# A change to a kernel

A Trainium2 kernel in raw Bass. Each change is traced through the code before it is run; then its result is given, and at the end why.

## The inputs

From the reference program:

~~~python
kernel_name = 'mk_gnn_resnorm_d4_gnn_r8_03eb74'
~~~

The reference program's inputs, by name, type and shape:

~~~text
x: float32 [1250, 1024]
src: int32 [21250]
dst: int32 [21250]
edge_type_8: int32 [21250]
L0_gnn_W: float32 [1024, 1024]
L0_gnn_b: float32 [1024]
L1_gnn_W_self0: float32 [1024, 1024]
L1_gnn_W_neigh0: float32 [1024, 1024]
L1_gnn_b0: float32 [1024]
L1_gnn_W_self1: float32 [1024, 1024]
L1_gnn_W_neigh1: float32 [1024, 1024]
L1_gnn_b1: float32 [1024]
L2_gnn_rms_w: float32 [1024]
L2_gnn_W_down: float32 [1024, 256]
L2_gnn_Wl: float32 [256, 256]
L2_gnn_Wr: float32 [256, 256]
L2_gnn_att: float32 [4, 64]
L2_gnn_W_up: float32 [256, 1024]
L3_gnn_weight: float32 [8, 1024, 1024]
L3_gnn_root: float32 [1024, 1024]
L3_gnn_bias: float32 [1024]
L3_gnn_w_gate: float32 [2048, 1024]
L3_gnn_b_gate: float32 [1024]
~~~

## The kernel

This version passes the check below. Parts that the changes do not touch are left out, as marked.

~~~python
from contextlib import ExitStack
import concourse.bass as bass
from concourse import mybir
F32 = mybir.dt.float32
F32R = mybir.dt.float32r
F16 = mybir.dt.float16
I32 = mybir.dt.int32
ALU = mybir.AluOpType
ACT = mybir.ActivationFunctionType
AX = mybir.AxisListType
N = 1250
D = 1024
NT = 10
EP = 128
ET = 167
E_LAST = 41
NREL = 8
ROWS = [128] * 9 + [98]
HW = [640, 610]
HC = [[(0, 384), (384, 256)], [(0, 384), (384, 226)]]
CH = [(0, 418), (418, 416), (834, 416)]
TPAD = 1280
RPAD = 10240
LN_EPS = 1e-5
RMS_EPS = 1e-6
NEG = -3.0e38
XS = 1024.0
KB = 1024
# ... lines 29 to 35 stand in the diff
NFR = 5
YS = 56.0
BH = 2 * NBR
NW = 8 * (16 - BH) + 16
UP_AT = {max(2 * r - 3, 0): r for r in range(1, NBR)}
NS, NU = 11, 4
SX2 = 248
HS = 1024 * YS
NMX = 16 * (NREL - NBR)
FOLD = [range(3 * n - 3, 3 * n) if 0 < n < 9 else range(24 + 56 * (n - 9) // 11, 24 + 56 * (n - 8) // 11) if n else range(0)
        for n in range(20)]
TALL = [NT] * BH
def behind(t):
    return min(max(int((t - 6) / (4.3 * NB)), 0), LAST_B)
SPLIT2 = [behind(17.3 * (n - 2) - 10) for n in range(16)]
SPLIT_WA = [behind(17.3 * (n + 1) - 10) for n in range(16)]
SPLIT_SLAB = [behind((215, 215, 232, 232, 250, 250, 250, 250, 267, 267, 267)[q] if q < NS else
                     270 + 5.5 * sum(TALL[:(q - NS) // 8]) + 2.75 * TALL[(q - NS) // 8]
                     + 0.343 * TALL[(q - NS) // 8] * ((q - NS) % 8 + 1)) for q in range(16 * NBR)]
SPLIT_X2 = [behind(SX2)] * 4 + [behind(SX2) + 1] * 4
PIECES = [[b] if b < NMX else [] for b in range(LAST_B + 1)]
EARLY_MX = {0: ((1, 0),), 1: ((1, 1), (1, 2)), 3: ((2, 0),), 4: ((2, 1),), 5: ((2, 2),), 6: ((3, 0),), 7: ((3, 1),), 8: ((3, 2),)}
class Signal:
    counted = False
    def __init__(self, h, step=1):
        self.h, self.step, self.n, self.at, self.total = h, step, 0, {}, 0
    def tick(self, *key):
        self.n += self.step
        self.at[key] = self.n
        return self.h, self.step
    def __call__(self, *key):
        return self.h, self.at[key] if Signal.counted else self.at.get(key, 0)
    def now(self):
        return self.h, self.n
class Banks:
    def __init__(self, tiles, nothing):
        self.tiles, self.of, self.former, self.out = tiles, {}, {}, {None: (nothing, 0)}
        self.start()
# ... lines 74 to 83 left out
    def at(self, *key):
        return self.tiles[self.of.get(key, 0)]
# ... lines 86 to 92 left out
    def wait_ge(self, h, v):
        if v > self.seen.get(h, 0):
            self.seen[h] = v
            self.e.wait_ge(h, v)
# ... lines 97 to 101 left out
    reciprocal = bn_stats = bn_aggr = op
def dedupe_groups(t0, n):
    return [list(range(g, min(g + 4, t0 + n))) for g in range(t0, t0 + n, 4)]
DUP0, DUP1 = ([(ts, slice(t0, min(t0 + n, ET)) if ts[-1] == min(t0 + n, ET) - 1 else None)
               for t0 in range(0, ET, n) for ts in dedupe_groups(t0, min(n, ET - t0))] for n in (17, 34))
def program(nc, x, xt, src, dst, ety, w0, b0, ws0, wn0, bb0, ws1, wn1, bb1, rmsw, wdown, wl, wr, att, wup, wupt,
            wrel, wslab, root, bias, wgate, bgate, out):
    ctx = ExitStack()
    with ctx:
        def at(name, shape, dt, kb):
            return nc.alloc_sbuf_tensor_at(name, shape, dt, offset=BASE + int(kb * KB))
        def dram(name, shape, dt=F32):
            return nc.dram_tensor(name, shape, dt, kind="Internal").ap()
        T0 = [dram(f"T0_{i}", (TPAD, N)) for i in range(3)]
        TR = dram("TR", (RPAD, N))
        EM = dram("EM", (TPAD, N * 4))
        X1 = dram("X1", (N, D))
        X2 = dram("X2", (N, D))
        HD = dram("HD", (N, D))
        ZD = dram("ZD", (N, D))
        BD = dram("BD", (N + 1, N))
        XW = dram("XW", (2, 8, 128, N))
        WW = dram("WW", (2, 8, 128, 2, 2, 128))
        GD = dram("GD", (128, 2, N))
        XL = dram("XL", (N, 256))
        XR = dram("XR", (N, 256))
        UD = dram("UD", (NBR, N, D))
        VD = dram("VD", (NBR, 2, 128, D))
        XD = dram("XD", (2, 128, NT, D), F16)
        UP = dram("UP", (128, 2, 8, 256))
        signals = []
        def steps(name):
            s = Signal(ctx.enter_context(nc.semaphore(name)))
            signals.append(s)
            return s
        def landed(name):
            s = Signal(ctx.enter_context(nc.semaphore(name)), 16)
# ... lines 139 to 149 stand in the diff
        z_in, x2_out = [landed(f"z_in{i}") for i in range(NZ)], [landed(f"x2_out{i}") for i in range(NZ)]
        rf_in, vf_out = [landed(f"rf_in{i}") for i in range(6)], [landed(f"vf_out{i}") for i in range(3)]
        up_in, up_out = landed("up_in"), landed("up_out")
        ww_in = [[landed(f"ww_in{layer}{i}") for i in range(2)] for layer in range(2)]
        wd_in, wlr_in, xl_out, ed_out = landed("wd_in"), landed("wlr_in"), landed("xl_out"), landed("ed_out")
        w2_in, wut_in = [landed(f"w2_in{i}") for i in range(3)], landed("wut_in")
        xw_out, ww_out = [landed(f"xw_out{i}") for i in range(3)], [landed(f"ww_out{i}") for i in range(2)]
        slab_w, u_out = [landed(f"slab_w{i}") for i in range(6)], [landed(f"u_out{i}") for i in range(NU)]
        u_in, v_in, xd_out, xd_in = [landed(f"u_in{i}") for i in range(4)], landed("v_in"), landed("xd_out"), landed("xd_in")
        xd_first = [landed(f"xd_first{i}") for i in range(2)]
        rows_in, em_put = [landed(f"rows_in{i}") for i in range(NG)], landed("em_put")
        dg_in = landed("dg_in")
        em_in, cg_in = [landed(f"em_in{i}") for i in range(3)], landed("cg_in")
        wu_in, x2_in, bg_in, acc_in = landed("wu_in"), landed("x2_in"), landed("bg_in"), landed("acc_in")
        sx_in = landed("sx_in")
        ws_in, gd_out, gd_in = [landed(f"ws_in{i}") for i in range(6)], landed("gd_out"), landed("gd_in")
        tr_in, w3_in = [landed(f"tr_in{i}") for i in range(NA)], [landed(f"w3_in{i}") for i in range(3)]
        xs_in, out_put = [landed(f"xs_in{i}") for i in range(3)], [landed(f"out_put{i}") for i in range(8)]
        psum = Banks([ctx.enter_context(nc.psum_tensor(f"ps{i}", [128, 512], F32)) for i in range(8)], P.h)
        ident = at("ident", [128, 128], F32, 0)
        lmask = at("lmask", [128, 128], F32, 0.5)
        zero_w = at("zero_w", [128, N], F32, 200.46875)
        bc = at("bc", [128, D], F32, 3)
        ei = at("ei", [EP, 3, ET], I32, 7)
        cnt = at("cnt", [EP, 2, ET], F32, 9)
        adr = at("adr", [EP, 2, ET], I32, 10.375)
        cg = at("cg", [EP, ET], F32, 9)
        dg = at("dg", [128, NT], F32, 17.96875)
        ef = at("ef", [EP, 3, ET], F32, 11.75)
        key = at("key", [EP, 2, ET], F32, 13.75)
        dup = at("dup", [EP, 2, ET], F32, 15.125)
        tt = [at(f"tt{i}", [128, 256], F32, 11.75 + i) for i in range(5)]
        trash_i = at("trash_i", [128, 2], I32, 17.5)
        trash = at("trash", [128, 2], F32, 17.53125)
        onesf = at("onesf", [128, 2], F32, 17.59375)
        rw = at("rw", [128, 8], F32, 17.625)
        brel = at("brel", [128, 8], F32, 17.65625)
        bg = at("bg", [128, 8], F32, 17.6875)
        ident16 = at("ident16", [128, 128], F16, 17.71875)
        deg = at("deg", [128, 10], F32, 17.96875)
        dis = at("dis", [128, 10], F32, 18.03125)
        dinv = at("dinv", [128, 10], F32, 18.09375)
        rms = at("rms", [128, 10], F32, 18.15625)
        t10 = at("t10", [128, 10], F32, 18.21875)
        mvb = at("mvb", [128, NT, 2], F32, 18.28125)
        rsd = at("rsd", [128, NT], F32, 18.375)
        vpe = at("vpe", [128, NT], F32, 18.4375)
        nmr = at("nmr", [128, NT], F32, 18.5)
        stb = at("stb", [128, NT, 4, 6], F32, 18.5625)
        onesb = at("onesb", [128, 128], F32R, 18.5625)
        O = 19.5
        eqj = at("eqj", [EP, 8, EP], F16, O + 186.25)
        wt = at("wt", [128, 8, D], F32, O + 40)
        upt = at("upt", [128, 8, 256], F32, O + 137)
        ups = at("ups", [128, 2, 8, 256], F32R, O + 145)
        vf = [at(f"vf{i}", [128, 512], F32, O + 161 + 2 * i) for i in range(3)]
        wmean = at("wmean", [128, 256], F32, O + 167)
        rf = [at(f"rf{i}", [128, 512], F32, O + 168 + 2 * i) for i in range(6)]
        sf = [at(f"sf{i}", [128, 2, 512], F32R, O + 112 + 4 * i) for i in range(6)]
# ... lines 209 to 215 stand in the diff
        ylo = at("ylo", [128, NT, D], F32R, O + 80)
        xT = at("xT", [128, 8, N], F32, O)
        xtl = at("xtl", [128, 8, N], F32R, O)
        xth = at("xth", [128, 8, N], F32R, O + 39.25)
        am = at("am", [128, NT, N], F16, O + 78.5)
        zt = [at(f"zt{i}", [128, D], F32, kb) for i, kb in enumerate((3, 11.75, O + 128, O + 132))]
        hhi = at("hhi", [128, NT, 256], F16, O + 127.5)
        hlo = at("hlo", [128, NT, 256], F16, O + 137.5)
        wb = [at(f"wb{i}", [128, 2, 8, 256], F16, O + 147.5 + 16 * i) for i in range(2)]
        xh16 = at("xh16", [128, 8, N], F16, O + 39.25)
        xl16 = at("xl16", [128, 8, N], F16, O + 58.875)
        ww_ = [[at(f"ww{layer}{i}", [128, 8, 128], F32, O + (120, 112)[layer] + 4 * i) for i in range(2)] for layer in range(2)]
        wm = at("wm", [128, 2, 16], F32, 17)
        wl_ = at("wl_", [128, 2, 4], F32, 17.125)
        ssc = at("ssc", [128, 2, 4], F32, 17.15625)
        und = at("und", [128, 2, 2], F32, 17.1875)
        dn = at("dn", [128, 2, NT], F32, 17.21875)
        wp = [at(f"wp{i}", [128, 8, 128], F32, O + 179.5 + 4 * i) for i in range(2)]
        lt = [at(f"lt{i}", [128, D], F32, O + 163.5 + 4 * i) for i in range(NL)]
        zl = [at(f"zl{i}", [128, D], F32, kb) for i, kb in enumerate(
            (11.75, *(O + v for v in (147.5, 151.5, 155.5, 159.5, 179.5, 183.5, 103.5, 107.5)), 1))]
        neg = at("neg", [128, N], F32, O + 32)
        wd = at("wd", [128, 8, 256], F32, O)
        wlr = at("wlr", [128, 2, 2, 256], F32, O + 135.5)
        xd = at("xd", [128, 2, N], F32, O + 94.5)
        wds = at("wds", [128, 2, 8, 256], F32R, O + 111.5)
        xlx = at("xlx", [128, NT, 4, 65], F32, O + 150)
        xrn = at("xrn", [128, NT, 256], F32, O + 160.25)
        atb = at("atb", [128, 256], F32, O + 171)
        zg = at("zg", [128, 9, 256], F32, O + 102.5)
        zg9 = at("zg9", [128, 1, 256], F32, 1)
        ed = at("ed", [128, NT, 4], F32, O + 187.5)
        wraw2 = [at(f"wraw2{i}", [128, 8, 128], F32, O + 172.25 + 4 * i) for i in range(3)]
        whl2 = [at(f"whl2{i}", [128, 2, 8, 128], F32R, O + 78.5 + 8 * i) for i in range(3)]
        wus = at("wus", [128, 2, 8, 256], F32R, O + 111.5)
        xw_t = [at(f"xw_t{i}", [128, 418], F32, 1 + 1.65625 * i) for i in range(3)]
        wa_t = at("wa_t", [128, 256], F32, 6)
# ... lines 253 to 267 left out
        gl = [at(f"gl{i}", [EP, NB, 256], F32, O + 129 + NB * i) for i in range(NG)]
        gr = [at(f"gr{i}", [EP, NB, 256], F32, O + 139 + NB * i) for i in range(NG)]
        ee = at("ee", [EP, ET, 4], F32, O + 184.5)
# ... lines 271 to 312 left out
        on = [at(f"on{i}", [128, D], F32, O + 80 + 4 * i) for i in range(2)]
# ... lines 314 to 327 left out
        def tensor(pe):
# ... lines 329 to 338 left out
            def equal_keys(n, ts):
                ps = psum.take("eq", n, ts[0], n=5)
                w.wait_ge(*V("key"))
                w.wait_ge(*G("const"))
                w.wait_ge(*psum.empty("eq", n, ts[0]))
                for m, t in enumerate(ts):
                    i = pe.matmul(ps[0:EP, EP * m:EP * m + EP], key[:, n, t:t + 1].broadcast_to([EP, EP]),
                                  ident[0:EP, 0:EP], start=True, stop=True)
# ... lines 347 to 355 left out
            def fold(q):
                g, k = q // 8, q % 8
                w.wait_ge(*V("sf", q))
                for m in range(2):
                    c = slice(128 * m, 128 * m + 128)
                    if k == 0:
                        ps = psum.take("fold", g, m, b=5 + (2 * g + m) % 3)
                        w.wait_ge(*psum.empty("fold", g, m))
                    ps, t = psum.at("fold", g, m), sf[q % 6]
# ... lines 365 to 367 left out
                    if k == 7:
                        i.then_inc(*P.tick("fold", g, m))
# ... lines 370 to 380 left out
            for n in range(20):
# ... lines 382 to 384 left out
                for q in FOLD[n]:
                    fold(q)
# ... lines 387 to 538 left out
            for g in range(BH):
                tall = TALL[g]
                for m0 in (0, tall // 2):
                    for m in range(m0, m0 + tall // 2):
                        psum.take("u", g, m)
                    for k in range(8):
                        t = sl[(8 * g + k) % NS]
                        w.wait_ge(*V("slab", 8 * g + k))
                        for m in range(m0, m0 + tall // 2):
# ... lines 548 to 558 left out
                            elif m == tall - 1:
                                i.then_inc(*P.tick("slab", 8 * g + k))
                P.at["slab", 8 * g + 7] = P.at["u", g, tall - 1]
# ... lines 562 to 730 left out
                        ps = psum.take("x3", h, o, c)
                        w.wait_ge(*psum.empty("x3", h, o, c))
                        for m, i in enumerate(TILES[h][c]):
                            r = ROWS[i]
                            for q, x in enumerate((xhb, xob)):
                                ins = pe.matmul(ps[:, 128 * m:128 * m + r], x[0:r, i, 128 * o:128 * o + 128],
                                                ident16[0:r, 0:r], start=(q == 0), stop=(q == 1))
                        ins.then_inc(*P.tick("x3", h, o, c))
                    if h == 1 and 0 < o < 6:
                        turn_out(o - 1)
            for i in range(5, NT):
                turn_out(i)
        def rsqrt(dve, w, y, v, t, *key):
            w.wait_ge(*A("sqrt", *key))
            dve.reciprocal(y, y).then_inc(*V.tick())
            w.wait_ge(*V.now())
            dve.tensor_tensor(t, v, y, ALU.mult).then_inc(*V.tick())
            w.wait_ge(*V.now())
            dve.tensor_tensor(t, t, y, ALU.mult).then_inc(*V.tick())
            w.wait_ge(*V.now())
            dve.tensor_scalar(out=t, in0=t, scalar1=-0.5, scalar2=1.5, op0=ALU.mult, op1=ALU.add).then_inc(*V.tick())
            w.wait_ge(*V.now())
            dve.tensor_tensor(y, y, t, ALU.mult).then_inc(*V.tick("rsqrt", *key))
        def rstd(dve, w, stage, i0, i1):
            w.wait_ge(*V.now())
            dve.tensor_scalar(out=vpe[:, i0:i1], in0=mvb[:, i0:i1, 1], scalar1=LN_EPS, scalar2=None,
                              op0=ALU.add).then_inc(*V.tick("vpe", stage, i0))
            rsqrt(dve, w, rsd[:, i0:i1], vpe[:, i0:i1], nmr[:, i0:i1], stage, i0)
            w.wait_ge(*V.now())
            s = V.tick(stage, i0)
            for i in range(i0, i1):
                V.at[stage, i] = V.n
            dve.scalar_tensor_tensor(out=nmr[:, i0:i1], in0=mvb[:, i0:i1, 0], scalar=-1.0, in1=rsd[:, i0:i1],
                                     op0=ALU.mult, op1=ALU.mult).then_inc(*s)
        def vector(dve):
            w = Waits(dve)
            def aggregate(i, n):
                r = ROWS[i]
# ... lines 769 to 774 stand in the diff
            dve.tensor_copy(ident16[:, :], ident[:, :]).then_inc(*V.tick())
            w.wait_ge(*G("ef"))
            dve.scalar_tensor_tensor(out=key[:, 0, :], in0=ef[:, 1, :], scalar=float(N), in1=ef[:, 0, :],
                                     op0=ALU.mult, op1=ALU.add).then_inc(*V.tick())
            dve.scalar_tensor_tensor(out=key[:, 1, :], in0=ef[:, 2, :], scalar=float(N), in1=ef[:, 0, :],
                                     op0=ALU.mult, op1=ALU.add).then_inc(*V.tick())
            w.wait_ge(*V.now())
            dve.scalar_tensor_tensor(out=key[:, 1, :], in0=key[:, 1, :], scalar=float(N), in1=ef[:, 1, :],
                                     op0=ALU.mult, op1=ALU.add).then_inc(*V.tick("key"))
            eq_turn = [0]
            def equal_keys(n, ts, whole):
                w.wait_ge(*P("eq", n, ts[0]))
                w.wait_ge(*V("key"))
                ps = psum.at("eq", n, ts[0])
                for m, t in enumerate(ts):
                    pv, j = ps[0:EP, EP * m:EP * m + EP], eq_turn[0] % 8
                    eq_turn[0] += 2
                    w.wait_ge(V.h, max(V.n - 6, 0))
                    dve.tensor_scalar(out=eqj[:, j, :], in0=pv, scalar1=key[:, n, t:t + 1], scalar2=0.0, op0=ALU.is_equal,
                                      op1=ALU.add, accum_out=cnt[:, n, t:t + 1]).then_inc(*V.tick())
                    s = psum.taken_out(V, "eq", n, ts[0]) if t == ts[-1] else V.tick()
                    dve.scalar_tensor_tensor(out=eqj[:, j + 1, :], in0=pv, scalar=key[:, n, t:t + 1], in1=lmask[0:EP, 0:EP],
                                             op0=ALU.is_equal, op1=ALU.mult, accum_out=dup[:, n, t:t + 1]).then_inc(*s)
                if whole is None:
                    return
                s = whole
                w.wait_ge(*V.now())
                dve.tensor_scalar(out=dup[:, n, s], in0=dup[:, n, s], scalar1=1.0, scalar2=None, op0=ALU.min).then_inc(*V.tick())
                dve.tensor_scalar(out=ef[:, n, s], in0=key[:, n, s], scalar1=trash[0:EP, n:n + 1], scalar2=-1.0,
                                  op0=ALU.subtract, op1=ALU.mult).then_inc(*V.tick())
                w.wait_ge(*V.now())
                dve.tensor_tensor(ef[:, n, s], ef[:, n, s], dup[:, n, s], ALU.mult).then_inc(*V.tick())
                w.wait_ge(*V.now())
                dve.tensor_tensor(adr[:, n, s], ef[:, n, s], key[:, n, s], ALU.add).then_inc(*V.tick("adr", n, ts[-1]))
            def project(n):
                i, j = n // 2, n % 2
                r, c = ROWS[i], slice(512 * j, 512 * j + 512)
                w.wait_ge(*P("y", n))
                w.wait_ge(*b_in("b0"))
                dve.tensor_tensor(yraw[0:r, i, c], psum.at("y", n)[0:r, :], bc[0:r, c], ALU.add).then_inc(
                    *psum.taken_out(V, "y", n))
            def low_fold(q):
                w.wait_ge(*A("rf", q))
                dve.tensor_tensor(sf[q % 6][:, 1, :], rf[q % 6][:, :], sf[q % 6][:, 0, :].bitcast(F32), ALU.subtract).then_inc(
                    *V.tick())
                dve.tensor_reduce(out=wmx[:, q:q + 1], in_=rf[q % 6][:, :], axis=AX.X, op=ALU.max,
                                  apply_absolute_value=True).then_inc(*V.tick("sf", q))
            for ts, whole in DUP0:
                equal_keys(0, ts, whole)
            dve.memset(mvb[:, :, :], 1.0).then_inc(*V.tick())
            w.wait_ge(*P("wmean"))
            dve.tensor_scalar(out=wmean[:, :], in0=psum.at("wmean")[:, 0:256], scalar1=1.0 / D, scalar2=None,
                              op0=ALU.mult).then_inc(*psum.taken_out(V, "wmean"))
            w.wait_ge(*V.now())
            dve.tensor_tensor(upt[:, :, :], upt[:, :, :], wmean[:, None, :].broadcast_to([128, 8, 256]),
                              ALU.subtract).then_inc(*V.tick("upt"))
            more = iter(DUP1)
            for n in range(20):
                if n == 1:
                    w.wait_ge(*A("ups"))
                    dve.tensor_tensor(ups[:, 1, :, :], upt[:, :, :], ups[:, 0, :, :].bitcast(F32), ALU.subtract).then_inc(
                        *V.tick("ups"))
                for q in FOLD[n]:
                    low_fold(q)
                project(n)
                for ts, whole in [g for _, g in zip(range(3), more)]:
                    equal_keys(1, ts, whole)
            dve.tensor_copy(onesb[:, :], onesf[:, 0:1].broadcast_to([128, 128])).then_inc(*V.tick("onesb"))
            dve.memset(deg[:, :], 1.0).then_inc(*V.tick())
            w.wait_ge(*V.now())
            dve.tensor_reduce(out=smx[:, 0:NBR], in_=wmx[:, :].rearrange("p (r q) -> p r q", r=NBR), axis=AX.X,
# ... lines 846 to 857 stand in the diff
                        w.wait_ge(*f("last"))
                if k == 9:
                    for f in tr_fill:
                        w.wait_ge(*f("tr"))
                dve.scalar_tensor_tensor(out=bp[0:r, k, :], in0=s0[0:r, :], scalar=1.0, in1=s2[0:r, :], op0=ALU.mult,
                                         op1=ALU.add, accum_out=dinv[0:r, k:k + 1]).then_inc(*V.tick("slab02", k))
                w.wait_ge(*V.now())
                blk = bp[0:r, k, 128 * k:128 * k + r]
                dve.tensor_tensor(blk, blk.bitcast(F32), ident[0:r, 0:r], ALU.add).then_inc(*V.tick("bp", k))
            w.wait_ge(*V.now())
            dve.memset(dgp[:, :, :], 0.0).then_inc(*V.tick())
            w.wait_ge(*P("rowsum"))
            for i in range(NT):
                m = 0
                for c, (c0, cn) in enumerate(CH):
                    lo, hi = max(128 * i, c0), min(128 * i + ROWS[i], c0 + cn)
                    if lo < hi:
                        w.wait_ge(*V.now())
                        dve.scalar_tensor_tensor(
                            out=dgj[:, m, 0:hi - lo], in0=psum.at("rowsum", c)[:, lo - c0:hi - c0], scalar=1.0,
                            in1=ident[:, lo - 128 * i:hi - 128 * i], op0=ALU.mult, op1=ALU.mult,
                            accum_out=dgp[:, m, i:i + 1]).then_inc(*V.tick())
                        m += 1
            for c in range(3):
                psum.out["rowsum", c] = V.now()
            w.wait_ge(*V.now())
            dve.tensor_tensor(dgp[:, 0, :], dgp[:, 0, :], dgp[:, 1, :], ALU.add).then_inc(*V.tick())
            w.wait_ge(*V.now())
            dve.tensor_copy(deg[:, 0:9], dgp[:, 0, 0:9]).then_inc(*V.tick())
            dve.tensor_copy(deg[0:98, 9:10], dgp[0:98, 0, 9:10]).then_inc(*V.tick("deg"))
            rsqrt(dve, w, dis[:, :], deg[:, :], t10[:, :], "dis")
            w.wait_ge(*V("rsqrt", "dis"))
            for j in range(2):
                c = slice(512 * j, 512 * j + 512)
                for i in range(NT):
                    r = ROWS[i]
                    w.wait_ge(*A("yhi", i, j))
# ... lines 895 to 1022 left out
            def finish_inner(q, i):
# ... lines 1024 to 1026 left out
                w.wait_ge(*b_in("bb0"))
# ... lines 1028 to 1039 left out
            def finish_outer(q, i):
# ... lines 1041 to 1044 left out
                w.wait_ge(*b_in("bb1"))
# ... lines 1046 to 1063 left out
            w.wait_ge(*bd_out("bd"))
            for layer in range(2):
# ... lines 1066 to 1070 left out
                for q in range(4):
# ... lines 1072 to 1106 left out
                    for i in range(NT):
                        if layer == 0:
# ... lines 1109 to 1113 left out
                            if (q, i) == (1, 9):
                                w.wait_ge(*b_in("bb0"))
# ... lines 1116 to 1201 left out
            def low_slab(q):
                t = sl[q % NS]
                w.wait_ge(*A("slab", q))
                dve.scalar_tensor_tensor(out=t[:, 1, :], in0=sw[q % 6][:, :], scalar=sbw[:, 0, q // 16:q // 16 + 1],
                                         in1=t[:, 0, :], op0=ALU.mult, op1=ALU.subtract).then_inc(*V.tick("slab", q))
# ... lines 1207 to 1218 left out
            for b, t0 in enumerate(range(0, ET, NB)):
                a, m = b % NG, min(NB, ET - t0)
# ... lines 1221 to 1228 left out
                dve.tensor_tensor(zl_, zr_, atb[0:EP, None, :].broadcast_to([EP, m, 256]), ALU.mult).then_inc(*V.tick())
# ... lines 1230 to 1234 left out
                dve.tensor_tensor(ee[:, t0:t0 + m, :], ee[:, t0:t0 + m, :], cg[:, t0:t0 + m, None].broadcast_to([EP, m, 4]),
# ... lines 1236 to 1452 left out
            def add_to_acc(n, rel, h, o):
                for c, (o0, cn) in enumerate(HC[h]):
# ... lines 1455 to 1466 left out
                    if rel == 0:
                        w.wait_ge(*bg_in("bg"))
                        w.wait_ge(*G("root", 8 * h + o))
# ... lines 1470 to 1536 left out
            for h in range(2):
# ... lines 1538 to 1544 left out
                for o in range(8):
                    s = 8 * (16 + h - BH) + o
                    xa = xs[(8 * h + o) % 3]
                    for c, (o0, cn) in enumerate(HC[h]):
# ... lines 1549 to 1553 left out
                        w.wait_ge(*G("xs", h, o))
# ... lines 1555 to 1558 left out
                        w.wait_ge(*A("tanh", h, o, c))
                        w.wait_ge(*P("x3", h, o, c))
                        dve.scalar_tensor_tensor(out=tmp[q][:, 0:cn], in0=px[:, 0:cn], scalar=-1.0 / XS, in1=tmp[q][:, 0:cn],
                                                 op0=ALU.mult, op1=ALU.add).then_inc(*V.tick())
                        w.wait_ge(*V.now())
                        dve.tensor_tensor(zz[q][:, 0:cn], zz[q][:, 0:cn], tmp[q][:, 0:cn], ALU.mult).then_inc(*V.tick())
                        w.wait_ge(*V.now())
                        t = psum.taken_out(V, "x3", h, o, c)
                        V.at["r", h, c] = V.at["r", 16 * h + 2 * o + c] = V.n
                        dve.scalar_tensor_tensor(out=av, in0=px[:, 0:cn], scalar=2.0 / XS, in1=zz[q][:, 0:cn], op0=ALU.mult,
                                                 op1=ALU.add).then_inc(*t)
                    if s + 2 < NW:
                        low3(s + 2)
                    if h == 1 and 0 < o < 6:
                        statistics(o - 1)
                        put_out(o - 1, o)
            for i0, i1 in ((5, 8), (8, 10)):
                for i in range(i0, i1):
                    statistics(i)
                put_out(i0, i1)
        def scalar(act):
            w = Waits(act)
            def root_of(y, v, vector_step, *key):
                w.wait_ge(*vector_step)
                act.activation(y, v, ACT.Sqrt).then_inc(*A.tick("sqrt", *key))
            def copy(o, i, *key):
                return act.activation(o, i, ACT.Copy).then_inc(*A.tick(*key))
            def load_fold(q):
                if q >= 6:
                    w.wait_ge(*V("sf", q - 6))
                act.dma_start(rf[q % 6][:, :], wslab[q // 8, q % 8]).then_inc(*rf_in[q % 6].tick(q))
            def put_fold(g):
                for m in range(2):
                    n = 2 * g + m
                    w.wait_ge(*P("fold", g, m))
                    if n >= 3:
                        w.wait_ge(*vf_out[n % 3](n - 3))
                    t = psum.taken_out(A, "fold", g, m)
# ... lines 1597 to 1602 stand in the diff
            w.wait_ge(*V("upt"))
            copy(ups[:, 0, :, :], upt[:, :, :], "ups")
            w.wait_ge(*V("ups"))
            act.dma_start(UP, ups[:, :, :, :].bitcast(F32)).then_inc(*up_out.tick("up"))
            for q in range(16 * NFR):
                if q >= 6:
                    w.wait_ge(*P("sf", q - 6))
                w.wait_ge(*rf_in[q % 6](q))
                copy(sf[q % 6][:, 0, :], rf[q % 6][:, :], "rf", q)
                if q + 5 < 16 * NFR:
                    load_fold(q + 5)
                if q % 8 == 3 and q > 8:
                    put_fold(q // 8 - 1)
            put_fold(2 * NFR - 1)
            for f in vf_out:
                f.at["last",] = f.n
            root_of(dis[:, :], deg[:, :], V("deg"), "dis")
            w.wait_ge(*V("rsqrt", "dis"))
            for j in range(2):
                c = slice(512 * j, 512 * j + 512)
                for i in range(NT):
                    r = ROWS[i]
                    act.mul(yhi[0:r, i, c], yraw[0:r, i, c], dis[0:r, i:i + 1]).then_inc(*A.tick("yhi", i, j))
            def turned_rows(stage, i, split):
                r = ROWS[i]
                for h in range(2):
                    pv = four(psum.at(stage, i, h), r)
                    s = (slice(None), slice(4 * h, 4 * h + 4), slice(128 * i, 128 * i + r))
                    w.wait_ge(*P(stage, i, h))
                    if stage == "x2T":
                        copy(xth[s], pv, stage, i, h)
                    elif split:
                        if stage == "hT":
                            w.wait_ge(*V("ssc", 1))
                        act.mul(xh16[s], pv, XS if stage == "xT" else ssc[:, 1, 2:3]).then_inc(*A.tick(stage, i, h))
                    else:
                        act.activation(xT[s], pv, ACT.Copy).then_inc(*psum.taken_out(A, stage, i, h))
# ... lines 1640 to 1667 left out
            def high_weights(layer, n, q):
                for m in range(2):
                    a = w_turn[0] % 2
                    w.wait_ge(*w_in[a](w_turn[0]))
                    if m == 0:
                        if layer == 0 and q == 0:
                            w.wait_ge(*P("am", 5 if n == 0 else 7, 2))
                            w.wait_ge(*bd_out("bd"))
# ... lines 1676 to 1812 left out
            def high_slab(q):
# ... lines 1814 to 1823 left out
                else:
                    w.wait_ge(*P("slab", q - NS))
                w.wait_ge(*slab_w[q % 6](q))
                w.wait_ge(*V("sbw"))
                act.mul(sl[q % NS][:, 0, :], sw[q % 6][:, :], sbw[:, 0, q // 16:q // 16 + 1]).then_inc(*A.tick("slab", q))
# ... lines 1829 to 1881 left out
            def exponentials(i, h):
# ... lines 1883 to 1887 left out
                if h == 3:
                    w.wait_ge(*G("apart", i, h))
# ... lines 1890 to 1989 left out
            def load_g(h):
                u = HW[h]
                w.wait_ge(*G("graw", h))
# ... lines 1993 to 2064 left out
        def gpsimd(pool):
            w = Waits(pool)
            pool.memset(ei[:, :, :], 0).then_inc(*G.tick("ei"))
            pool.memset(zero_w[:, :], 0.0).then_inc(*G.tick("zero_w"))
            pool.memset(ident[:, :], 0.0).then_inc(*G.tick("ident"))
            pool.memset(lmask[:, :], 1.0).then_inc(*G.tick("lmask"))
            w.wait_ge(*G("ident"))
            pool.affine_select(out=ident[:, :], in_=ident[:, :], compare_op=ALU.not_equal, fill=1.0, base=0,
                               pattern=[[-1, 128]], channel_multiplier=1).then_inc(*G.tick())
            w.wait_ge(*G("lmask"))
            pool.affine_select(out=lmask[:, :], in_=lmask[:, :], compare_op=ALU.is_gt, fill=0.0, base=0,
                               pattern=[[-1, 128]], channel_multiplier=1).then_inc(*G.tick())
            pool.iota(trash_i[:, 0:1], pattern=[[0, 1]], base=N * N, channel_multiplier=1).then_inc(*G.tick())
            pool.iota(trash_i[:, 1:2], pattern=[[0, 1]], base=NREL * N * N, channel_multiplier=1).then_inc(*G.tick())
            pool.memset(onesf[:, :], 1.0).then_inc(*G.tick("const"))
            w.wait_ge(*V("ef"))
            for n, v in ((1, N), (2, NREL)):
                pool.affine_select(out=ef[:, n, :], in_=ef[:, n, :], compare_op=ALU.is_gt, fill=float(v),
                                   base=ET * (EP - 1) + E_LAST, pattern=[[-1, ET]], channel_multiplier=-ET).then_inc(
                    *G.tick("ef"))
# ... lines 2085 to 2089 left out
            for t, n in enumerate(ORDER):
                if n == 0:
                    w.wait_ge(*t0_fill0("t0"))
# ... lines 2093 to 2096 left out
                w.wait_ge(*V("adr", 0, min(t // 17 * 17 + 16, ET - 1)))
                add_counts(T0[n], 0, t, TPAD * N - 1).then_inc(*t0_add[n].tick(t))
# ... lines 2099 to 2102 left out
            def times(t):
                w.wait_ge(*bd_out("bd"))
# ... lines 2105 to 2107 left out
            for t in range(ET):
                w.wait_ge(*tr_add.now())
                w.wait_ge(*V("adr", 1, min(t // 34 * 34 + 33, ET - 1)))
                add_counts(TR, 1, t, RPAD * N - 1).then_inc(*tr_add.tick("last"))
                for c in range(*(max(0, u - 20) + min(max(0, u - 60), 20) for u in (t, t + 1))):
                    if c < ET:
# ... lines 2114 to 2122 left out
            for t in range(ET):
# ... lines 2124 to 2126 left out
                for to, table, row in ((gl, XL, 0), (gr, XR, 1)):
                    pool.indirect_dma_start(
                        out=to[a][:, m, :], out_offset=None, in_=table,
                        in_offset=bass.IndirectOffsetOnAxis(ap=ei[:, row, t:t + 1], axis=0)).then_inc(
# ... lines 2131 to 2133 left out
            for t in range(ET - LAG, ET):
                put_logits(t)
            for g, (i, h) in enumerate(heads):
                if h == 3:
# ... lines 2138 to 2141 left out
                    pool.tensor_copy(pb[g % 6][0:r, :], eb[i % 3][0:r, :, h]).then_inc(*G.tick("apart", i, h))
# ... lines 2143 to 2152 left out
            for n in range(16):
                h, o = n // 8, n % 8
                av = acc[:, o, 640 * h:640 * h + HW[h]]
                w.wait_ge(*V("root", n))
                w.wait_ge(*A("rsb"))
                pool.tensor_tensor(av, av, rsb[:, 640 * h:640 * h + HW[h]], ALU.mult).then_inc(*G.tick("root", n))
            def load_g(h):
                w.wait_ge(*gd_in("gd", h))
                pool.tensor_tensor(graw[:, :, 0:HW[h]], graw[:, :, 0:HW[h]],
                                   rsb[:, None, 640 * h:640 * h + HW[h]].broadcast_to([128, 2, HW[h]]), ALU.mult).then_inc(
                    *G.tick("graw", h))
            def load_gate(h, o):
                n = 8 * h + o
                if n < 2:
                    w.wait_ge(*P("wm", 15, 7, 1))
                    w.wait_ge(*V("u"))
                else:
                    w.wait_ge(*P("zg", (n - 2) // 8, (n - 2) % 8, 1))
                pool.dma_start(gw[o % 2][:, :, :, :], WW[1, o]).then_inc(*ws_in[o % 2].tick("gate", h, o))
                u, xa = HW[h], xs[n % 3]
                w.wait_ge(*xs_in[n % 3](n))
                pool.tensor_tensor(xa[:, 0:u], xa[:, 0:u], rsb[:, 640 * h:640 * h + u], ALU.mult).then_inc(*G.tick("xs", h, o))
            load_g(0)
            for h in range(2):
                load_gate(h, 0)
                load_gate(h, 1)
                if h:
                    load_g(1)
                for o in range(6):
                    load_gate(h, o + 2)
        def sync(sp):
            w = Waits(sp)
            def fill(table, value, r0, r1):
                u = value.shape[1]
                n = (r1 - r0) // 128 * (table.shape[1] // u)
                return sp.dma_start(table[r0:r1, :].rearrange("(p a) (b f) -> p (a b) f", p=128, f=u),
                                    value[:, None, :].broadcast_to([128, n, u]), allow_slow_non_contiguous=False)
# ... lines 2190 to 2196 stand in the diff
                    *edges.tick("edges"))
            w.wait_ge(*G("zero_w"))
            fill(T0[0], zero_w, 0, TPAD).then_inc(*t0_fill0.tick("t0"))
            sp.dma_start(BD[N:N + 1, :], zero_w[0:1, :]).then_inc(*bd_out.tick())
            for n in range(36):
                s = paced[n % 2]
                w.wait_ge(*s.now())
                if n < 20:
                    i, c = 1 + n // 10, n % 10
                    fill(T0[i], zero_w, 128 * c, 128 * c + 128).then_inc(*s.tick("t0", i))
                else:
                    k, to, of = (n - 20) // 2, (xin, wt)[n % 2], (xt, w0)[n % 2]
                    sp.dma_start(to[:, k, :], of[:, k, :]).then_inc(*s.tick("w0"))
            bias_rows(b0).then_inc(*b_in.tick("b0"))
            for c in range(80):
                f, t = tr_fill[c % 2], 40 + 3 * c // 2
                w.wait_ge(*f.now())
                w.wait_ge(*t0_add[ORDER[t]](t))
                fill(TR, zero_w, 128 * c, 128 * c + 128).then_inc(*f.tick("tr"))
# ... lines 2216 to 2226 stand in the diff
            def load_x(i):
                sp.dma_start(zt[i % NX][0:ROWS[i], :], x[128 * i:128 * i + ROWS[i], :]).then_inc(*x_in[i % NX].tick(i))
            def load_piece_of(layer, j):
                if j < 16:
                    if j < 2:
                        w.wait_ge(*(V("deg") if layer == 0 else P("am", 9, 2)))
                    else:
                        w.wait_ge(*V("wm", layer, j - 2))
                    sp.dma_start(ww_[layer][j % 2][:, :, :], sage_weights[layer][j // 8][j % 8]).then_inc(
                        *ww_in[layer][j % 2].tick(j))
            for i in range(NX):
                load_x(i)
            load_piece_of(0, 0)
            load_piece_of(0, 1)
            for i in range(NT):
                if i > 0 and i + 3 < NT:
                    w.wait_ge(*P("xT", i - 1, 1))
                    w.wait_ge(*x1_out[(i - 1) % NX](i - 1))
                    load_x(i + 3)
                load_piece_of(0, 2 * i + 2)
                load_piece_of(0, 2 * i + 3)
            w_turn = [0]
            def load_loops():
                w.wait_ge(*V("rsqrt", "dis"))
                for i in range(NT):
                    a0, r = 128 * i * (N + 1), ROWS[i]
                    sp.dma_start(dg[0:r, i:i + 1], BD.rearrange("a b -> (a b)").rearrange("(c d) -> c d", d=1)[
                        a0:a0 + (r - 1) * (N + 1) + 1:N + 1, :], allow_slow_non_contiguous=True).then_inc(*dg_in.tick("dg"))
            def load_weights(layer, n, q):
                for m in range(2):
                    a = w_turn[0] % 2
                    if w_turn[0] < 2:
                        w.wait_ge(*P("am", 9, 2))
                        w.wait_ge(*bd_out("bd"))
                        if w_turn[0] == 0:
                            load_loops()
                    else:
# ... lines 2264 to 2306 left out
            bias_rows(bb0).then_inc(*b_in.tick("bb0"))
# ... lines 2308 to 2319 left out
            bias_rows(bb1).then_inc(*b_in.tick("bb1"))
# ... lines 2321 to 2346 left out
            def load_slab(q):
                w.wait_ge(*(V("w2", 15) if q < 6 else V("slab", q - 6)))
# ... lines 2349 to 2537 left out
_INS = ["x", "x_t", "src", "dst", "edge_type_8", "L0_gnn_W", "L0_gnn_b", "L1_gnn_W_self0", "L1_gnn_W_neigh0", "L1_gnn_b0",
# ... lines 2539 to 2563 left out
~~~

## The check

Each version is built for the chip and then run in the instruction-level simulator with its race detector on. The run must end, and the outputs must be finite and agree with the reference within bounds. A version can fail by a data race, a semaphore race, a deadlock, NaN or inf, wrong values, a read of memory that it has not written, or a refusal by the build. The simulator fills memory that was never written with NaN and refuses most reads of bytes that still belong to an earlier tile. The race detector takes semaphore waits and drains, with what follows from them, as order. Queue order serves between TensorE's matmuls and transposes, except in the row-tile case below; on another engine it does not order a compute instruction's write after an earlier compute instruction's read, whatever the distance. It also counts as data races, when nothing orders them, two engines on one PSUM bank and 32-partition quadrant, reads included; two matmuls from different row tiles of one tiling mode into one bank and quadrant; and two Pool instructions in which different Q7 cores both read or both write the same 16 partitions, the cores being counted from each operand's start partition. A wait on an engine's compute instruction covers its earlier compute instructions. Most reads of SBUF or PSUM bytes last written under another tensor's name are refused, padding included.

## Change 1, to the kernel above

~~~diff
--- before.py
+++ after.py
@@ -29,7 +29,7 @@
 BASE = 16512
 NX, NL, NZ, NB, NPT, NA, LAG = 4, 4, 10, 3, 11, 3, 5
 NG, LAST_B = 3, (ET - 1) // NB
-ORDER = ([0] * 9 + [0, 1] * 9 + [1, 2, 0] * ET)[:ET]
+ORDER = ([0] * 3 + [1, 0] * 3 + [2, 1, 0] * ET)[:ET]
 TURN_D = (8, 9, 2, 3, 4, 5, 6, 7, 0, 1)
 HALVES = [(h, rel) for rel in range(NREL) for h in range(2)]
 NBR = 5
@@ -139,11 +139,11 @@
             signals.append(s)
             return s
         P, V, A, G = steps("tensor_done"), steps("vector_done"), steps("scalar_done"), steps("gpsimd_done")
-        edges, t0_fill0, b_in = landed("edges"), landed("t0_fill0"), landed("b_in")
+        edges, edges_to, t0_fill0, b_in = landed("edges"), landed("edges_to"), landed("t0_fill0"), landed("b_in")
         paced = [landed(f"paced{i}") for i in range(2)]
         tr_fill, em_fill = [landed(f"tr_fill{i}") for i in range(2)], landed("em_fill")
         t0_add, tr_add = [landed(f"t0_add{i}") for i in range(3)], landed("tr_add")
-        slab_in, bd_out = [landed(f"slab_in{i}") for i in range(5)], landed("bd_out")
+        slab_in, bd_out = [landed(f"slab_in{i}") for i in range(7)], landed("bd_out")
         x_in, x1_out = [landed(f"x_in{i}") for i in range(NX)], [landed(f"x1_out{i}") for i in range(NX)]
         w_in, t_out = [landed(f"w_in{i}") for i in range(2)], [landed(f"t_out{i}") for i in range(5)]
         t_in, h_in = [landed(f"t_in{i}") for i in range(5)], [landed(f"h_in{i}") for i in range(NL)]
@@ -209,7 +209,7 @@
         xin = at("xin", [128, 8, N], F32, O + 72)
         yraw = at("yraw", [128, NT, D], F32, O)
         bp = at("bp", [128, NT, N], F32R, O + 137)
-        slab = [at(f"slab{i}", [128, N], F32, O + 111.5 + 5 * i) for i in range(5)]
+        slab = [at(f"slab{i}", [128, N], F32, O + 72 + 5 * i) for i in range(7)]
         dgj = at("dgj", [128, 2, 128], F32, O + 120)
         dgp = at("dgp", [128, 2, NT], F32, O + 121)
         yhi = at("yhi", [128, NT, D], F32R, O + 40)
@@ -769,6 +769,7 @@
                 w.wait_ge(*V.now())
                 dve.bn_aggr(mvb[0:r, i, :], stb[0:r, i, 0:n, :].rearrange("p a b -> p (a b)")).then_inc(*V.tick())
             w.wait_ge(*edges("edges"))
+            w.wait_ge(*edges_to("edges"))
             dve.tensor_copy(ef[:, :, :], ei[:, :, :]).then_inc(*V.tick("ef"))
             w.wait_ge(*G("const"))
             dve.tensor_copy(trash[:, :], trash_i[:, :]).then_inc(*V.tick())
@@ -846,12 +847,12 @@
                               op=ALU.max).then_inc(*V.tick("wmx"))
             for k in range(NT):
                 r = ROWS[k]
-                s0, s1, s2 = (slab[(3 * k + n) % 5] for n in range(3))
-                w.wait_ge(*slab_in[3 * k % 5](3 * k))
-                w.wait_ge(*slab_in[(3 * k + 1) % 5](3 * k + 1))
+                s0, s1, s2 = (slab[(3 * k + n) % 7] for n in range(3))
+                w.wait_ge(*slab_in[3 * k % 7](3 * k))
+                w.wait_ge(*slab_in[(3 * k + 1) % 7](3 * k + 1))
                 dve.tensor_tensor(s0[0:r, :], s0[0:r, :], s1[0:r, :], ALU.add).then_inc(*V.tick("slab1", k))
                 w.wait_ge(*V.now())
-                w.wait_ge(*slab_in[(3 * k + 2) % 5](3 * k + 2))
+                w.wait_ge(*slab_in[(3 * k + 2) % 7](3 * k + 2))
                 if k == 0:
                     w.wait_ge(*up_out("up"))
                     for f in vf_out:
@@ -1597,6 +1598,11 @@
                     act.activation(vf[n % 3][:, :], psum.at("fold", g, m)[:, :], ACT.Copy).then_inc(*t)
                     w.wait_ge(*A.now())
                     act.dma_start(VD[g // 2, m, :, 512 * (g % 2):512 * (g % 2) + 512], vf[n % 3][:, :]).then_inc(*vf_out[n % 3].tick(n))
+            w.wait_ge(*G("ei"))
+            whole = ET * (EP - 1)
+            act.dma_start(ei[0:EP - 1, 1, :], dst[0:whole].rearrange("(p t) -> p t", t=ET)).then_inc(*edges_to.tick())
+            act.dma_start(ei[EP - 1:EP, 1, 0:E_LAST], dst[whole:whole + E_LAST].rearrange("(p t) -> p t", p=1)).then_inc(
+                *edges_to.tick("edges"))
             act.dma_start(upt[:, :, :], wupt).then_inc(*up_in.tick("up"))
             for q in range(5):
                 load_fold(q)
@@ -2190,7 +2196,7 @@
             def bias_rows(v):
                 return sp.dma_start(bc[:, :], v.rearrange("(a n) -> a n", a=1).broadcast_to([128, D]))
             w.wait_ge(*G("ei"))
-            for n, a in enumerate((src, dst, ety)):
+            for n, a in ((0, src), (2, ety)):
                 whole = ET * (EP - 1)
                 sp.dma_start(ei[0:EP - 1, n, :], a[0:whole].rearrange("(p t) -> p t", t=ET)).then_inc(*edges.tick())
                 sp.dma_start(ei[EP - 1:EP, n, 0:E_LAST], a[whole:whole + E_LAST].rearrange("(p t) -> p t", p=1)).then_inc(
@@ -2216,11 +2222,11 @@
             for u in range(30):
                 k, n = u // 3, u % 3
                 w.wait_ge(*t0_add[n]("last"))
-                if u >= 5:
-                    w.wait_ge(*V("slab1" if (u - 5) % 3 == 1 else "slab02", (u - 5) // 3))
+                if u >= 7:
+                    w.wait_ge(*V("slab1" if (u - 7) % 3 == 1 else "slab02", (u - 7) // 3))
                 elif u == 0:
-                    w.wait_ge(*P("fold", 2 * NFR - 1, 1))
-                sp.dma_start(slab[u % 5][0:ROWS[k], :], T0[n][128 * k:128 * k + ROWS[k], :]).then_inc(*slab_in[u % 5].tick(u))
+                    w.wait_ge(*P("y", 19))
+                sp.dma_start(slab[u % 7][0:ROWS[k], :], T0[n][128 * k:128 * k + ROWS[k], :]).then_inc(*slab_in[u % 7].tick(u))
             w.wait_ge(*V("bp", 9))
             for k in range(NT):
                 sp.dma_start(BD[128 * k:128 * k + ROWS[k], :], bp[0:ROWS[k], k, :].bitcast(F32)).then_inc(*bd_out.tick("bd"))
~~~

### Trace

1. Hunks, in order.
 - `ORDER`: which of `T0[0..2]` takes edge tile t.
 - New semaphore `edges_to`; `slab_in` grows from 5 to 7.
 - `slab`: five tensors at O+111.5 become seven at O+72+5i.
 - Vector: extra wait on `edges_to`; slab indices mod 7.
 - Scalar: waits `G("ei")`, loads `dst` into `ei[:, 1, :]` on its own queue.
 - Sync: loads only `src` and `ety` on `edges`.
 - Sync slab loop: slots mod 7, reuse distance 7, first wait `P("y", 19)` instead of `P("fold", 9, 1)`.

2. `ORDER` is now 0,0,0,1,0,1,0,1,0, then 2,1,0 repeated, cut to 167. Table 1 is first used at t=3, table 2 at t=9, earlier than before. Could an add precede its table's fill? For n=0 the wait `t0_fill0("t0")` is printed. The wait for the other tables lies in lines 2093-2096, left out, so it cannot be quoted. The fills tick `s.tick("t0", i)`, keyed by table and not by t, on both `paced` semaphores. They wait only on `G("zero_w")` and on each other, so an early add would stall, not deadlock. Nothing printed ties the fill wait to a position in `ORDER`.

3. Other users of `ORDER`: the TR fill uses `t = 40 + 3 * c // 2`, t=40 at c=0, 99 or 100 mid-way (c=40 gives 100), and 158 at c=79. It waits `t0_add[ORDER[t]](t)`, and the tick is `t0_add[n].tick(t)` with the same n, so the key always exists and is below 167. Those adds need `V("adr", 0, ...)`, produced by vector's first loop, which depends on `edges`, `edges_to` and PE keys only. No cycle. The sum over three tables is of whole counts, so redistribution leaves it unchanged.

4. The `dst` load. `ei` is zeroed by Pool with tick "ei"; scalar waits `G("ei")` before both DMAs, so the write-after-write is ordered. Rows 0..126 take 167*127 = 21209 values, and row 127 takes 41: 21250 in all, the same ranges as the old loop. `edges` now reaches 2*2*16 = 64, keyed at its last tick; `edges_to` reaches 32. Vector waits for both full totals, so no partial completion of two in-flight DMAs can satisfy either wait. The three `ei` rows are disjoint.

5. Who else reads `ei[:, 1, :]`? Pool's gathers use `ap=ei[:, row, t:t + 1]` with row 1. Pool earlier executes `w.wait_ge(*V("ef"))`, and the `ef` copy comes after vector's wait on `edges_to`. The order is transitive. Both DMAs are issued from ACT and are plain fp-free int copies, legal on HWDGE. Scalar waits only on Pool's first instruction there, so no cycle.

6. Semaphore room: the printed declarations add to about 155 with the three new ones. The Trainium skill's overview gives 256 on the core, of which some are reserved, so this likely fits.

7. Slab placement. Each slab is 5000 B in a 5120 B step; seven cover O+72 to just under O+107. Overlaps with the tensors used just before and just after: `xin` (40000 B, O+72 to O+111.06), `yhi` (O+40 to O+80), `ylo` (O+80 to O+120). `wt` ends exactly at O+72; `sf` starts at O+112; `bp` at O+137.
 Does the first load destroy `xin` under a reader? `xin` feeds the y matmuls, and vector's `project` waits `P("y", n)` for n up to 19. Sync waits `P("y", 19)` before u=0. A wait on that instruction covers the earlier PE ones. The remaining folds work from `sf`, outside the slabs. The y matmul body is among omitted lines, but y 19 is the last of `for n in range(20)`.

8. Slab ring. Slot u%7. u=0..6 go without reuse. u=7: j=0, waits `slab02` 0, the last reader of s0 at k=0. u=8: j=1, `slab1` 0, the last reader of s1. u=9: j=2, `slab02` 0. u=15: j=8, `slab02` 2. u=29: j=22, `slab1` 7. Vector at k=2 uses 6, 7, 8 → slots 6, 0, 1; at k=9: 27, 28, 29 → slots 6, 0, 1. Both sides match. Deadlock? k=0 needs u=0..2 and k=2 needs u=8, which needs `slab1` 0: forward only.
 Each slot's semaphore is raised again only after vector, having waited for the earlier value, ticked. No ambiguous increment.
 Rows: k=9 loads 98 and reads 98; k<9 loads 128 and reads 128. No stale name is read.

9. The removed fold wait carried order for others. Does vector's `bp` write at k=0 (O+137 on) still follow the readers of `upt`, `ups`, `vf`, `rf`? Vector waits `up_out("up")` and every `f("last")` of `vf_out`. The DMA n=19 on `vf_out[1]` is issued by scalar after `P("fold", 9, 1)`, which covers all PE reads of `ups` and `sf`. Scalar's own `rf` copies are covered by `A("rf", q)` in `low_fold`, and vector's `rf` reads by `w.wait_ge(*V.now())` ahead of the write. These waits sit directly before `slab02`, k=0, hence before any `bp` write.

10. The earlier write `slab1`, k=0, precedes those waits. Previously its bytes lay over `sf`; now they lie over `xin`, which sync's wait releases. It touches no fold buffer.

11. `dgj` and `dgp` at O+120 and O+121 lie over `sf[2]` (O+120 to O+124). They are written after `slab02`, so after the `vf_out` waits. `zt[2..3]` (O+128 to O+136) are loaded after sync's `V("bp", 9)`, and `ww_` at O+120 after that and `V("deg")`; both inherit the fold order through vector.

12. After the slabs: scalar writes `yhi` only after `V("rsqrt", "dis")`, later than every slab read. Vector writes `ylo` after its own wait on the same value. All slab DMAs were awaited by vector before. Hidden tensors placed inside O+72..107 could matter, but anything live during the folds would collide with `xin`, and anything kept across layer 0 with `yhi`/`ylo`; `wmx` and `smx` fall under those.

13. T0 reads: each load still waits `t0_add[n]("last")`, keyed per table. V at k=9 still waits `tr_fill`, and sync has issued those fills before the slab loop, so no wait loops back.

14. Weighing: no fault in printed lines. The riskiest new access is vector's k=0 write into `bp` without the old fold wait, closed by `w.wait_ge(*f("last"))` over `vf_out`; next is the slab load over `xin`, closed by `w.wait_ge(*P("y", 19))`. The remainder of risk is the unseen fill wait for tables 1 and 2. The forecast is a pass.

Verdict before the run: it passes the check (chance of passing: 88 in 100).

### Result

The version passed the check. It also gave the right result on a Trainium2 chip.

## Why change 1 passed

A near version failed with a semaphore race:

~~~text
SemaphoreRace: DVE (I-25139) waits for semaphore $104 edges >= 64, which can be met by SP (I-342) (incremented it to 16), Activation (I-32808) (incremented it to 32), SP (I-343) (incremented it to 48), Activation (I-32809) (incremented it to 64) and also by SP (I-343) (incremented it to 48), Activation (I-32809) (incremented it to 64), SP (I-344) (incremented it to 80), SP (I-345) (incremented it to 96): on hardware the wait may pass after either.
~~~

From that version to this one:

~~~diff
--- before.py
+++ after.py
@@ -140,5 +140,5 @@
             return s
         P, V, A, G = steps("tensor_done"), steps("vector_done"), steps("scalar_done"), steps("gpsimd_done")
-        edges, t0_fill0, b_in = landed("edges"), landed("t0_fill0"), landed("b_in")
+        edges, edges_to, t0_fill0, b_in = landed("edges"), landed("edges_to"), landed("t0_fill0"), landed("b_in")
         paced = [landed(f"paced{i}") for i in range(2)]
         tr_fill, em_fill = [landed(f"tr_fill{i}") for i in range(2)], landed("em_fill")
@@ -770,4 +770,5 @@
                 dve.bn_aggr(mvb[0:r, i, :], stb[0:r, i, 0:n, :].rearrange("p a b -> p (a b)")).then_inc(*V.tick())
             w.wait_ge(*edges("edges"))
+            w.wait_ge(*edges_to("edges"))
             dve.tensor_copy(ef[:, :, :], ei[:, :, :]).then_inc(*V.tick("ef"))
             w.wait_ge(*G("const"))
@@ -1600,7 +1601,7 @@
             w.wait_ge(*G("ei"))
             whole = ET * (EP - 1)
-            act.dma_start(ei[0:EP - 1, 1, :], dst[0:whole].rearrange("(p t) -> p t", t=ET)).then_inc(*edges.tick())
+            act.dma_start(ei[0:EP - 1, 1, :], dst[0:whole].rearrange("(p t) -> p t", t=ET)).then_inc(*edges_to.tick())
             act.dma_start(ei[EP - 1:EP, 1, 0:E_LAST], dst[whole:whole + E_LAST].rearrange("(p t) -> p t", p=1)).then_inc(
-                *edges.tick("edges"))
+                *edges_to.tick("edges"))
             act.dma_start(upt[:, :, :], wupt).then_inc(*up_in.tick("up"))
             for q in range(5):
~~~

The easiest break is the split edge load. SP now loads `src` and `ety`, ACT loads `dst`, and vector's `ef` copy needs all three rows of `ei`. The near version ticked one semaphore, `edges`, from both queues. Six DMAs of 16 bring it to 96, yet DVE (I-25139) waited for 64. The message lists one way there through SP I-342 and I-343 with Activation I-32808 and I-32809, and another set of increments with SP I-343, Activation I-32809, SP I-344 and SP I-345. So 64 did not say which rows had landed. The printed lines do not show why the value came out as 64.

Here `edges` is raised only by SP's four DMAs, 4 * 16 = 64, and `edges_to` only by ACT's two, 32. `w.wait_ge(*edges("edges"))` and `w.wait_ge(*edges_to("edges"))` each ask for the full total, which only one set of increments can make. The deciding rule is in the message and in the Trainium skill's page on DMA: where DMAs in flight with no order between them share a semaphore, only the full count of them proves that data has landed.

The slab move holds as well. `w.wait_ge(*P("y", 19))` frees `xin`, the distance of 7 in the waits matches `u % 7`, and `w.wait_ge(*up_out("up"))` with `w.wait_ge(*f("last"))` still stands before the first `bp` write.

The trace in hindsight. The forecast was right. Step 4 decided it: both totals, 64 and 32, are full counts with one issuing queue each. Steps 7 to 9 closed the slab move.

Step 3 is false in "99 or 100 mid-way": `40 + 3 * c // 2` gives 98 at c=39, 100 at c=40 and 101 at c=41, so 99 never occurs. Its "only" is false too: before its first loop vector also waits `G("const")` and `G("ef")`, which Pool ticks before its adds, so there is still no cycle.

Step 2 left the fill wait for tables 1 and 2 open, since it lies in left-out lines; the pass settles that doubt for the simulator. Step 12 reasoned about tensors whose placement is not printed, `wmx` and `smx` among them. Step 7 took the y matmul body as unseen.

To carry over. When part of a group of DMA loads moves to another issuing queue, check, for each semaphore the consumer waits on, that every increment is either counted by the wait or ordered after the wait or after the increments that it counts.
